# A change to a kernel

A Trainium2 kernel in raw Bass. Each change is traced through the code before it is run; then its result is given, and at the end why.

## The inputs

From the reference program:

~~~python
kernel_name = 'mk_conv_seq_d4_conv_nhwc512_r4_7338f1'
~~~

The reference program's inputs, by name, type and shape:

~~~text
x: float32 [8, 32, 32, 128]
L0_conv_gn_scale: float32 [128]
L0_conv_gn_bias: float32 [128]
L0_conv_w_qkv: float32 [128, 384]
L0_conv_w_out: float32 [128, 128]
L0_conv_b_out: float32 [128]
L1_conv_t: float32 [8]
L1_conv_gn_scale: float32 [128]
L1_conv_gn_bias: float32 [128]
L1_conv_w_qkv: float32 [128, 384]
L1_conv_b_qkv: float32 [384]
L1_conv_w_out: float32 [128, 128]
L1_conv_b_out: float32 [128]
L2_conv_ln_g: float32 [128]
L2_conv_ln_b: float32 [128]
L2_conv_Wq: float32 [128, 128]
L2_conv_bq: float32 [128]
L2_conv_Wk: float32 [128, 128]
L2_conv_bk: float32 [128]
L2_conv_Wv: float32 [128, 128]
L2_conv_bv: float32 [128]
L2_conv_Wp: float32 [128, 128]
L2_conv_bp: float32 [128]
L3_conv_gamma: float32 [128]
L3_conv_beta: float32 [128]
L3_conv_wq: float32 [128, 128]
L3_conv_bq: float32 [128]
L3_conv_wk: float32 [128, 128]
L3_conv_bk: float32 [128]
L3_conv_wv: float32 [128, 128]
L3_conv_bv: float32 [128]
L3_conv_wp: float32 [128, 128]
L3_conv_bp: float32 [128]
~~~

## The kernel

This version passes the check below. Parts that the changes do not touch are left out, as marked.

~~~python
from contextlib import ExitStack
import numpy as np
import concourse.bass as bass
from concourse import mybir
P = 128
IMAGES, TOKENS, CHANNELS = 8, 1024, 128
HEADS, HD = 8, 16
GROUP = 4
KT = TOKENS // P
HALF = TOKENS // 2
QT = KT // 2
LAYERS_WITH_HEADS = 2
HEAD_STAGES = [(0, 0), (0, 1)] + [s for i in range(IMAGES - 2) for s in ((1, i), (0, i + 2))] + [(1, 6), (1, 7)]
FULL_STAGES = [(2, 0), (2, 1)] + [s for i in range(IMAGES - 2) for s in ((3, i), (2, i + 2))] + [(3, 6), (3, 7)]
FULLS_AFTER = {4: 1, 6: 2, 8: 2, 10: 2, 12: 2, 14: 2, 15: 5}
ROUNDS_OF_STAGE = 4
STAGE_SLOTS = KT * ROUNDS_OF_STAGE
ROUNDS = ROUNDS_OF_STAGE * len(HEAD_STAGES)
SLOTS = KT * ROUNDS
TILES = GROUP * KT
PROB_RING = 3
WORK_BANKS = 3
SUMS = 8
HEAD_SCALE = float(HD) ** -0.5
FULL_SCALE = float(CHANNELS) ** -0.5
GN_EPS, LN_EPS = 1e-5, 1e-3
Q_PART = [0, 0, 1]
K_PART = [0, 1, 0]
PARTS = 2
PARTS_RING = 3
STACK = HD * len(Q_PART)
SHIFT = 2
SHIFTS = 2 * SHIFT
ROWS = P // 2
HEAD_PAIRS = HEADS // 2
F32, F32R = mybir.dt.float32, mybir.dt.float32r
ALU = mybir.AluOpType
ACT = mybir.ActivationFunctionType
AX_X = mybir.AxisListType.X
GN_STEPS, LN_STEPS = 8, 8
NO_BANK = ("stats", "apply", "lnstats0", "lnstats1", "lnapply0", "lnapply1")
SMALL = ("gn1", "gn2")
TAKEN_BY_ACT = ("in", "up", "back", "v")
PROJECTIONS = ("k0", "k1", "q0", "q1", "v0", "v1")
SPLIT = ("k0", "k1", "q0", "q1")
HALVES = PROJECTIONS + ("out0", "out1")
NORM = ("stats", "", "gn1", "", "gn2", "", "apply")
NORM_FAST = ("stats", "gn1", "gn2", "apply")
def half_of(name):
    return int(name[-1]) if name[-1] in "01" else 0
def kind_of(name):
    return name if name in ("gn1", "gn2") else name.rstrip("01")
class Plan:
    FIRST_TILES = 40
    def __init__(self):
        self.beats, self.head_beat, self.full_beat = [], {}, {}
        n = 0
        for g in range(len(HEAD_STAGES)):
            for s in range(STAGE_SLOTS):
                self.head_beat[g, s] = len(self.beats)
                self.beats.append(("head", STAGE_SLOTS * g + s))
            for _ in range(KT * FULLS_AFTER.get(g, 0)):
                self.full_beat[n] = len(self.beats)
                self.beats.append(("full", n))
                n += 1
# ... lines 66 to 72 left out
        self.narrow = {c for b, (kind, _) in enumerate(self.beats)
                       if kind == "full" or len(self.tiles.get(b, [])) < 4 for c in self.extra.get(b, []) if c[0] == "chunk" and c[1] in HALVES}
        self.order = self.first()
        for b in range(len(self.beats)):
            self.order += self.beat(b)
        m = self.full_tiles // 2 - 1
# ... lines 79 to 81 left out
    def in_pairs(self, item):
        return (item[0] in ("pair", "scores", "turn") or
                item[0] == "chunk" and item[1] not in NO_BANK + SMALL and item not in self.narrow)
    def in_work(self, item):
        return (item[0] in ("tile", "shift") or item[0] == "chunk" and item[1] not in NO_BANK and
                not self.in_pairs(item))
    def place_remainders(self):
        for n in reversed(range(len(self.order))):
            item = self.order[n]
            if item[0] != "chunk" or item[1] not in SPLIT:
                continue
            at, pairs, works = n + 1, 0, 0
            while at < len(self.order) and self.order[at][0] not in ("tile", "write", "values", "rest"):
                pairs += self.in_pairs(self.order[at])
                works += self.in_work(self.order[at])
# ... lines 97 to 99 left out
            else:
                at += at < len(self.order) and self.order[at][0] == "tile"
            self.order.insert(at, ("rest", *item[1:]))
    def put(self, beat, *items):
        self.extra.setdefault(beat, []).extend(items)
    def h(self, g, slot):
        return self.head_beat[g, 0] + slot
    def f(self, k, t):
        return self.full_beat[KT * k] + t
    def chain(self, beat, layer, image, names):
        for n in names:
            for m in n.split("+") if n else ():
                self.put(beat, ("chunk", m, layer, image))
            beat += 1
        return beat
# ... lines 115 to 129 left out
    def place_chunks(self):
        h, f, put = self.h, self.f, self.put
        one = list(PROJECTIONS)
        two = ["k0+k1+q0+q1", "v0+v1"]
        ln = ["up", "lnstats0", "lnstats1", "lnapply0", "lnapply1", "back"]
        ln_fast = ["up", "lnstats0+lnstats1", "lnapply0+lnapply1", "back"]
        last = IMAGES - 1
        for i in range(IMAGES):
# ... lines 138 to 141 left out
            if i >= 2:
                at = h(g0 - 2, {2: 24, 3: 23, 4: 18}.get(i, 14))
                put(at - (12 if i == 2 else 5), ("load", i))
                at = self.chain(at, 0, i, ["in", "stats", "gn1", "gn2"])
                self.chain(at + (1 if i == 4 else 0), 0, i, ["apply"])
                self.project(h(g0 - 1, 1), 0, i, one)
            self.chain(h(g0, 28), 0, i, ["out0"])
# ... lines 149 to 189 left out
        for b, (kind, _) in enumerate(self.beats):
# ... lines 191 to 225 left out
    STACK_SLOTS = 11
    FULL_BEAT_WEIGHT = 1.1
    DUE_BEFORE = 5
# ... lines 229 to 243 left out
    def tiles_of(self, b):
        groups = []
        for r, n in self.tiles.get(b, []):
            groups.append([("tile", r, n)])
            if n == 3 and r > 0 and ("shift", r - 1) not in self.shifted:
                groups[-1].append(("shift", r - 1))
                self.shifted.add(groups[-1][-1])
        for r, n in self.tiles.get(b - 1, [])[-1:]:
            if n == TILES - 1 and ("shift", r) not in self.shifted:
                groups[:1] = [(groups[0] if groups else []) + [("shift", r)]]
                self.shifted.add(("shift", r))
        return groups
    PATTERNS = {0: "PCPV", 1: "TPCPV", 2: "TPCTPV", 3: "TPCTPTV", 4: "TPCTTPTV"}
    CHUNK_PATTERNS = {0: "PPCV", 1: "TPPCV", 2: "TPTPCV", 3: "TPTPTCV", 4: "TPTCTPTV"}
    def beat(self, b):
        kind, n = self.beats[b]
        groups, extra = self.tiles_of(b), list(self.extra.get(b, []))
        kinds = [self.beats[a][0] if 0 <= a < len(self.beats) else None for a in range(b - 2, b + 3)]
        def take(count):
            taken = sum(groups[:count], [])
            del groups[:count]
            return taken
        if kind == "head":
            r, s = n // KT, n % KT
# ... lines 268 to 280 left out
            chunk = any(c[0] == "chunk" and c[1] not in NO_BANK for c in extra)
            for step in (self.CHUNK_PATTERNS if chunk else self.PATTERNS)[min(4, len(groups))]:
                if step == "P" and pairs:
                    order.append(pairs.pop(0))
# ... lines 285 to 291 left out
            if kinds[3] == "full":
                m = self.beats[b + 1][1]
                order += [("scores", m), ("values", n), ("outputs", r), ("scores", m + 1)]
                groups = self.tiles_of(b + 1)
                order += take(len(groups) - 2) + [("back", r)] + take(2)
            return order
        if kinds[1] == "head":
# ... lines 299 to 309 left out
        if kinds[1] == "full":
            order += self.full_values(n - 1)
        order += take(len(groups)) + extra
        if kinds[3] == "head":
            u = self.beats[b + 2][1]
            order += self.full_values(n)[:QT // 2] + [("pair", 2 * u)]
            order += self.full_values(n)[QT // 2:] + [("pair", 2 * u + 1)]
        return order
    def full_values(self, n):
        return [("pv", n // 2, QT * (n % 2) + k) for k in range(QT)]
    def follows_full(self, u):
        b = self.head_beat[u // STAGE_SLOTS, u % STAGE_SLOTS]
        return b > 0 and self.beats[b - 1][0] == "full"
    def count(self):
        self.bank, self.before, held, n = {}, {}, {}, 0
        self.use, self.takes, self.chunks = {}, {}, []
        self.gn, self.ln, self.roots, self.tile_nth = {}, {}, {}, {}
        self.pairs_before, pairs_held = {}, {}
        self.probs_before, probs_held = {}, {}
        self.outs_before, outs_held = {}, None
        self.tmp_before, tmp_held = {}, None
        ring = 0
        self.half, self.rows_first, self.upper = {}, {}, {}
        for item in self.order:
            kind = item[0]
            if kind == "tile":
                self.tile_nth[item] = len(self.tile_nth)
                rows = item[2] % 2
            if kind == "pair":
                self.rows_first[item] = 1 - rows
# ... lines 340 to 348 left out
                pairs_held[self.half[item]] = item
            if kind == "shift" or kind == "chunk" and item[1] not in NO_BANK:
                self.use[item] = len(self.use)
            if kind == "chunk" and item[1] in SPLIT:
                self.upper[item[1:]] = len(self.upper)
            elif kind in ("shift", "rest") or kind == "chunk" and item[1] not in NO_BANK:
                taken = ("chunk", *item[1:]) if kind == "rest" else item
                self.takes[taken] = sum(self.taker(c) == self.taker(item) for c in self.takes)
            if kind == "chunk" and item[1] == "stats":
                self.gn[item[2:]] = len(self.gn)
            if kind == "chunk" and item[1] == "lnstats0":
                self.ln[item[2:]] = len(self.ln)
            if kind == "chunk" and item[1] in ("gn2", "lnstats1"):
                self.roots[item[2:]] = len(self.roots)
        phase = []
        first = {}
        for b, (kind, n) in enumerate(self.beats):
            if kind == "head":
                phase.append(n)
                if b + 1 == len(self.beats) or self.beats[b + 1][0] == "full":
                    for u in phase:
                        first[u] = phase[0]
                    phase = []
        self.prob = {u: (u - first[u] + 2) % PROB_RING for u in first}
        for b, (kind, n) in enumerate(self.beats):
# ... lines 374 to 386 left out
        for item in self.order:
# ... lines 388 to 391 left out
        for item in self.order:
# ... lines 393 to 401 left out
    def taker(self, item):
        return "act" if item[0] == "chunk" and kind_of(item[1]) in TAKEN_BY_ACT else "dve"
def attention_blocks(nc, x, weights, vectors, averages, out):
    plan = Plan()
    with ExitStack() as ctx:
        def sb(name, shape, dt=F32):
            return ctx.enter_context(nc.sbuf_tensor(name, shape, dt))
        def psum(name, shape, dt=F32):
            return ctx.enter_context(nc.psum_tensor(name, shape, dt))
        def sem(name):
            return ctx.enter_context(nc.semaphore(name))
# ... lines 413 to 440 left out
        stats = sb("stats", [P, KT, nc.vector.BN_STATS_DIM])
        mv = sb("mv", [P, KT, 2])
        gmean = sb("gmean", [P, 1])
        dev = sb("dev", [P, 1])
        var_in = sb("var_in", [P, 1])
        var_eps = sb("var_eps", [P, KT])
        rstd = sb("rstd", [P, KT])
        gscale = sb("gscale", [P, 1])
        gshift = sb("gshift", [P, 2])
        neg_max1 = sb("neg_max1", [P, SUMS])
        sum1 = sb("sum1", [P, SUMS])
# ... lines 452 to 462 left out
        def w_of(layer, n):
            return w[:, (3 * layer + n) * P:(3 * layer + n + 1) * P]
        def w_out(layer, g=0):
            n = 12 + (2 * layer + g if layer < 2 else 2 + layer)
            return w[:, n * P:(n + 1) * P]
        def vec_of(layer, n):
            return vec[:, 5 * layer + n:5 * layer + n + 1]
        pairs = psum("pairs", [P, 2, 2, HALF])
        outs = psum("outs", [P, HALF])
        work = psum("work", [P, WORK_BANKS, HALF])
        k_scratch = nc.dram_tensor("k_scratch", [len(K_PART), HD, HEADS, 2, HALF], F32, kind="Internal").ap()
        q_scratch = nc.dram_tensor("q_scratch", [len(Q_PART), HD, 2, HEADS, HALF], F32, kind="Internal").ap()
# ... lines 475 to 489 left out
        taken_by = {n: sem(f"taken_by_{n}") for n in ("act", "dve")}
        gn_step = sem("gn_step")
        ln_step = sem("ln_step")
        rstd_ready = sem("rstd_ready")
        h_ready = sem("h_ready")
# ... lines 495 to 519 left out
        y_stored = [sem("y0_stored"), sem("y1_stored")]
        def taken(*chunk):
            item = chunk if chunk[0] == "shift" else ("chunk", *chunk)
            return taken_by[plan.taker(item)], plan.takes[item] + 1
        def bank_of(item):
            if item in plan.bank:
                return work[:, plan.bank[item], :]
            both = pairs[:, plan.half[item], :, :]
            return both[:, 0, :] if item[0] == "chunk" and item[1][-1] in "01" else both.rearrange("p a k -> p (a k)")
        def tiles_of(half):
            return slice(QT * half, QT * (half + 1))
        def columns_of(half):
            return slice(HALF * half, HALF * (half + 1))
        def heads_of(r):
            return GROUP // 2 * (r // 2 % 2), r % 2, r // ROUNDS_OF_STAGE % 2
        def h_of(layer, i):
            return h1[:, i % 2, :] if layer == 1 else h[:, :]
        def normed_of(layer, i):
            return tmp_columns if layer == 3 else x0[:, i % 2, :]
        def loaded_image(i):
            return y2[:, 1, :, :] if i == 1 else tmp[:, :, :]
        def image_at(tensor, i):
            return tensor[i].rearrange("(p j) c -> p j c", j=KT)
        def full_stage(n):
            return (n // KT, *FULL_STAGES[n // KT])
        def parts_of(name, layer, i):
            if layer < LAYERS_WITH_HEADS:
                both = parts[:, (4 * plan.head_index[layer, i] + SPLIT.index(name)) % PARTS_RING, :, :]
            else:
                to = q_full if name[0] == "q" else k_full
                both = to[:, plan.full_index[layer, i] % 2, :, columns_of(half_of(name))]
            return both[:, 0, :], both[:, 1, :]
        def bias_of(name, layer):
            return qbias[:, layer:layer + 1] if name[0] == "q" else vec_of(layer, 3)
        def y_done(layer, i, pairs_of_tiles):
            return f_y, QT * plan.full_index[layer, i] + pairs_of_tiles
        def tmp_free(use):
            before = plan.tmp_before[use]
            if before is None:
                return None
            if before[0] == "load":
                return taken("in", 0, before[1])
            if before[0] == "ln":
                return taken("back", 2, before[1])
            return h_ready, plan.gn[3, before[1]] + 1
        with nc.Block() as block:
            @block.sync
            def _(sp):
                def load(i):
                    if i >= 2:
                        sp.wait_ge(*tmp_free(("load", i)))
                    sp.dma_start(loaded_image(i), image_at(x, i)).then_inc(image_loaded[i % 2], 16)
                def write(g, c):
                    n, half, at = SPLIT[c][0], half_of(SPLIT[c]), (4 * g + c) % PARTS_RING
                    sp.wait_ge(*taken(SPLIT[c], *HEAD_STAGES[g]))
                    if g > 0:
                        sp.wait_ge(stacked[n + "0"], 32 * g)
                        sp.wait_ge(stacked[n + "1"], 32 * g)
                    for b, part in enumerate(K_PART if n == "k" else Q_PART):
                        to = k_scratch[b, :, :, half, :] if n == "k" else q_scratch[b, :, half, :, :]
                        to = to.rearrange("r h t -> h r t")
                        sp.dma_start(to, parts[:, at, part, :].bitcast(F32)).then_inc(parts_out[at], 16)
# ... lines 582 to 601 left out
                def shift(r):
                    first, a, i = heads_of(r)
                    sp.wait_ge(*taken("shift", r))
                    for half in range(2):
                        for j in range(SHIFT):
                            at = ROWS * (half + 1) - SHIFT + j
                            row = qs[at:at + 1, i, a, first:first + GROUP // 2, :]
                            part = shift_parts[TILES // 4 * half:TILES // 4 * (half + 1), j, :]
                            sp.dma_start(row.rearrange("o h (n q) -> o (h n) q", n=QT).bitcast(F32),
                                         part.bitcast(F32)).then_inc(shift_in[r % 2], 16)
                def store(m):
                    k, layer, i = full_stage(2 * m)
                    final = k + 1 == len(FULL_STAGES)
                    if layer != 3 or m % 2 == 0 and not final:
                        return
                    tiles = slice(2 * (m % QT) - (0 if final else 2), 2 * (m % QT) + 2)
                    sp.wait_ge(f_y, m + 1)
                    sp.dma_start(image_at(out, i)[:, tiles, :], y2[:, i % 2, tiles, :]
                                 ).then_inc(y_stored[i % 2], 16)
# ... lines 621 to 644 left out
                sp.wait_ge(y_stored[0], 16 * 2 * IMAGES // 2)
                sp.wait_ge(y_stored[1], 16 * (2 * (IMAGES // 2 - 1) + QT))
            @block.gpsimd
            def _(pool):
                def inverse_root(layer, i):
                    n = KT if layer == 2 else 1
                    if layer == 2:
                        pool.wait_ge(ln_step, LN_STEPS * plan.ln[layer, i] + 6)
                    else:
                        pool.wait_ge(*taken("gn2", layer, i))
                    nc.gpsimd.tensor_tensor(rstd[:, 0:n], var_eps[:, 0:n], minus_half[:, 0:n],
                                            ALU.pow).then_inc(rstd_ready, 1)
                def scale_outputs(r):
                    g, half = r // 2 % 2, r % 2
                    pool.wait_ge(o_inverse, r + 1)
                    if r >= ROUNDS_OF_STAGE:
                        pool.wait_ge(o_ready, 2 * (r // ROUNDS_OF_STAGE - 1) + half + 1)
                    inv = o_inv[:, :].unsqueeze(2).to_broadcast([P, HALF // 32, HD])
                    nc.gpsimd.tensor_tensor(o_both[:, half, :, HD * g:HD * (g + 1)], o_turn[:, :, 0:HD], inv,
                                            ALU.mult).then_inc(o_scaled, 1)
                def add_bias(layer, i):
                    if layer == 2:
                        pool.wait_ge(ln_step, LN_STEPS * (plan.ln[layer, i] + 1))
                        to = x2tok[:, :, :]
                    else:
                        pool.wait_ge(*taken("up", 3, i))
                        to = y2[:, i % 2, :, :]
                    if plan.full_index[layer, i] == 0:
                        pool.wait_ge(biases_ready, 1)
                    bias = obias_row[:, layer - 2, :].unsqueeze(1).to_broadcast([P, KT, CHANNELS])
                    nc.gpsimd.tensor_tensor(to, to, bias, ALU.add).then_inc(skip_ready, 1)
                for half in range(2):
                    first = ROWS * half + ROWS // 2
                    nc.gpsimd.memset(k_stack[first:first + ROWS // 2, :].bitcast(F32), 1.0).then_inc(ones_ready, 1)
                    pool.wait_ge(ones_ready, half + 1)
                for item in plan.order:
                    kind = item[0]
                    if kind == "outputs":
                        scale_outputs(item[1])
                    if kind != "chunk":
                        continue
                    name, layer, i = item[1:]
                    if name in ("gn2", "lnstats1"):
                        inverse_root(layer, i)
                    elif name == "lnapply1" or name == "up" and layer == 3:
                        add_bias(layer, i)
            @block.scalar
            def _(act):
                def chunk(item):
                    _, name, layer, i = item
                    kind, half = kind_of(name), half_of(name)
                    if kind == "apply":
                        act.wait_ge(gn_step, GN_STEPS * (plan.gn[layer, i] + 1))
                        nc.scalar.activation(h_of(layer, i), normed_of(layer, i), ACT.Identity,
                                             bias=gshift[:, 1:2], scale=gscale[:, :]).then_inc(h_ready, 1)
                    if kind not in TAKEN_BY_ACT and name not in SPLIT:
                        return
# ... lines 702 to 714 left out
                    elif kind == "back":
                        last = nc.scalar.activation(h[:, :], bank, ACT.Identity,
                                                    bias=vec_of(layer, 1), scale=vec_of(layer, 0))
                    elif kind == "v" and layer < LAYERS_WITH_HEADS:
                        to = v_heads[:, plan.head_index[layer, i] % 2, tiles_of(half), 0:HEADS * (HD + 1)]
# ... lines 720 to 732 left out
                def shift(r):
                    act.wait_ge(bank_full, plan.use["shift", r] + 1)
                    if r > 0:
                        act.wait_ge(shift_in[(r - 1) % 2], 16 * SHIFTS * ((r + 1) // 2))
                    nc.scalar.copy(shift_parts[:, 0, :], bank_of(("shift", r))[0:TILES // 2, 0:P]
                                   ).then_inc(shift_hi, 1)
                def probs_free(use):
                    before = plan.probs_before[use]
                    if before is None:
                        return
                    kind, n = before
                    if kind == "values":
                        act.wait_ge(pv_done, n + 1)
                    elif kind == "turned":
                        act.wait_ge(f_turned, n + 1)
                    elif kind == "pv":
                        act.wait_ge(f_pv, n + 1)
                def exp(t):
                    u, n = t // 2, t % 2
                    if n == 0:
                        probs_free(("exp", u))
                    act.wait_ge(pair_full, t + 1)
                    nc.scalar.activation(probs[:, plan.prob[u], 2 * n:2 * n + 2, :],
                                         pairs[:, plan.half["pair", t], :, :], ACT.Exp,
                                         scale=HEAD_SCALE).then_inc(exp_done, 1)
                def full_exp(n):
                    act.wait_ge(f_max, n + 1)
                    probs_free(("f_exp", n))
                    nc.scalar.activation(p_full[:, n % 2, :], bank_of(("scores", n)), ACT.Exp,
                                         bias=neg_max1[:, n % SUMS:n % SUMS + 1],
                                         accum_out=sum1[:, n % SUMS:n % SUMS + 1]).then_inc(f_exp, 1)
                def full_copy(n):
                    act.wait_ge(f_turned, n + 1)
                    m = n // 2
                    if n % 2 == 0:
                        probs_free(("turn", m))
                    nc.scalar.copy(pT_full[m % 2][:, :, P * (n % 2):P * (n % 2 + 1)],
                                   bank_of(("turn", n)).rearrange("p (k q) -> p k q", q=P)).then_inc(f_copied, 1)
# ... lines 771 to 782 left out
                        full_copy(item[1])
            @block.vector
            def _(dve):
                def chunk(item):
                    _, name, layer, i = item
                    kind, half = kind_of(name), half_of(name)
                    if (layer, i) in plan.gn:
                        step0 = GN_STEPS * plan.gn[layer, i]
                    if (layer, i) in plan.ln:
                        ln_step0 = LN_STEPS * plan.ln[layer, i]
                    if kind == "stats":
                        dve.wait_ge(*taken({0: "in", 1: "out1", 3: "up"}[layer], 0 if layer == 1 else layer, i))
                        for t in range(2):
                            nc.vector.bn_stats(stats[:, t, :], normed_of(layer, i)[:, columns_of(t)]
                                               ).then_inc(gn_step, 1)
                        dve.wait_ge(gn_step, step0 + 2)
                        nc.vector.bn_aggr(mv[:, 0, :], stats[:, 0:2, :]).then_inc(gn_step, 1)
                    elif kind == "gn1":
                        dve.wait_ge(bank_full, plan.use[item] + 1)
                        nc.vector.tensor_copy(gmean[:, :], bank_of(item)[:, 0:1]).then_inc(taken_by["dve"], 1)
                        dve.wait_ge(*taken(name, layer, i))
                        nc.vector.tensor_tensor(dev[:, :], mv[:, 0, 0:1], gmean[:, :], ALU.subtract
                                                ).then_inc(gn_step, 1)
                        dve.wait_ge(gn_step, step0 + 4)
                        nc.vector.scalar_tensor_tensor(var_in[:, :], dev[:, :], dev[:, :], mv[:, 0, 1:2],
                                                       ALU.mult, ALU.add).then_inc(gn_step, 1)
                    elif kind == "gn2":
                        dve.wait_ge(bank_full, plan.use[item] + 1)
                        nc.vector.tensor_scalar(var_eps[:, 0:1], bank_of(item)[:, 0:1], GN_EPS, None, ALU.add
                                                ).then_inc(taken_by["dve"], 1)
                    elif kind == "apply":
                        dve.wait_ge(rstd_ready, plan.roots[layer, i] + 1)
                        if plan.gn[layer, i] > 0:
                            dve.wait_ge(h_ready, plan.gn[layer, i])
                        nc.vector.tensor_tensor(gscale[:, :], rstd[:, 0:1], vec_of(layer, 0), ALU.mult
                                                ).then_inc(gn_step, 1)
                        dve.wait_ge(gn_step, step0 + 6)
                        nc.vector.tensor_tensor(gshift[:, 0:1], gmean[:, :], gscale[:, :], ALU.mult
                                                ).then_inc(gn_step, 1)
                        dve.wait_ge(gn_step, step0 + 7)
                        nc.vector.tensor_tensor(gshift[:, 1:2], vec_of(layer, 1), gshift[:, 0:1], ALU.subtract
                                                ).then_inc(gn_step, 1)
                    elif kind == "lnstats":
                        if half == 0:
                            dve.wait_ge(*taken("up", layer, i))
                        for j in range(QT * half, QT * (half + 1)):
                            last = nc.vector.bn_stats(stats[:, j, :], x2tok[:, j, :])
                        last.then_inc(ln_step, 1)
                        dve.wait_ge(ln_step, ln_step0 + 3 * half + 1)
                        for j in range(QT * half, QT * (half + 1)):
                            last = nc.vector.bn_aggr(mv[:, j, :], stats[:, j, :])
                        last.then_inc(ln_step, 1)
                        dve.wait_ge(ln_step, ln_step0 + 3 * half + 2)
                        nc.vector.tensor_scalar(var_eps[:, tiles_of(half)], mv[:, tiles_of(half), 1],
                                                LN_EPS, None, ALU.add).then_inc(ln_step, 1)
                    elif kind == "lnapply":
                        if half == 0:
                            dve.wait_ge(rstd_ready, plan.roots[layer, i] + 1)
                            if tmp_free(("ln", i)):
                                dve.wait_ge(*tmp_free(("ln", i)))
                        for j in range(QT * half, QT * (half + 1)):
                            last = nc.vector.tensor_scalar(tmp[:, j, :], x2tok[:, j, :], mv[:, j, 0:1],
                                                           rstd[:, j:j + 1], ALU.subtract, ALU.mult)
                        last.then_inc(ln_step, 1)
                    elif kind == "out":
# ... lines 848 to 851 left out
                        nc.vector.scalar_tensor_tensor(x_of[:, i % 2, columns_of(half)], bank_of(item),
                                                       obias[:, layer:layer + 1], x_of[:, i % 2, columns_of(half)],
                                                       ALU.add, ALU.add).then_inc(taken_by["dve"], 1)
                def rest(name, layer, i):
                    upper, to = parts_of(name, layer, i)
                    dve.wait_ge(upper_ready, plan.upper[name, layer, i] + 1)
                    nc.vector.scalar_tensor_tensor(to, bank_of(("chunk", name, layer, i)), bias_of(name, layer),
                                                   upper.bitcast(F32), ALU.add, ALU.subtract
                                                   ).then_inc(taken_by["dve"], 1)
                def shift(r):
                    dve.wait_ge(shift_hi, r + 1)
                    nc.vector.tensor_tensor(shift_parts[:, 1, :], bank_of(("shift", r))[0:TILES // 2, 0:P],
                                            shift_parts[:, 0, :].bitcast(F32), ALU.subtract
                                            ).then_inc(taken_by["dve"], 1)
                def tile_maximum(r, n):
                    t = plan.tile_nth["tile", r, n]
                    dve.wait_ge(tile_full, t + 1)
                    column = TILES // 2 * (n % 2) + n // 2
                    nc.vector.tensor_reduce(part_max[:, r % 2, column:column + 1], bank_of(("tile", r, n)),
                                            AX_X, ALU.max, negate=True).then_inc(tile_max, 1)
                    if n == TILES - 1:
                        dve.wait_ge(tile_max, t + 1)
                        nc.vector.tensor_reduce(neg_max[:, r % 2, :],
                                                part_max[:, r % 2, :].rearrange("p (n a) -> p n a", a=2),
                                                AX_X, ALU.min).then_inc(max_ready, 1)
                def turn_outputs(r):
                    dve.wait_ge(pv_done, KT * (r + 1))
                    if r > 0:
                        dve.wait_ge(o_scaled, r)
                    nc.vector.transpose(o_turn[:, :, :].rearrange("p b c -> p (b c)"), outs[:, :]
                                        ).then_inc(o_turned, 1)
                    dve.wait_ge(o_turned, r + 1)
                    nc.vector.reciprocal(o_inv[:, :], o_turn[:, :, HD]).then_inc(o_inverse, 1)
                def turn_back(r):
                    dve.wait_ge(o_scaled, r + 1)
                    if r > ROUNDS_OF_STAGE:
                        last_out = ("out1", *HEAD_STAGES[r // ROUNDS_OF_STAGE - 1])
                        if r % 2:
                            last_out = ("out0", *HEAD_STAGES[r // ROUNDS_OF_STAGE])
                        dve.wait_ge(bank_full, plan.use["chunk", *last_out] + 1)
                    elif r % 2:
                        dve.wait_ge(bank_full, plan.use["chunk", "out0", *HEAD_STAGES[0]] + 1)
                    nc.vector.transpose(oT[:, :],
                                        o_both[:, r % 2, :, :].rearrange("p b c -> p (b c)")).then_inc(o_ready, 1)
                def full_max(n):
                    dve.wait_ge(f_scores, n + 1)
                    nc.vector.tensor_reduce(neg_max1[:, n % SUMS:n % SUMS + 1],
                                            bank_of(("scores", n)), AX_X, ALU.max, negate=True).then_inc(f_max, 1)
                def full_inverse(n):
                    dve.wait_ge(f_exp, n + 1)
                    nc.vector.reciprocal(inv1[:, n % SUMS:n % SUMS + 1], sum1[:, n % SUMS:n % SUMS + 1]
                                         ).then_inc(f_inv, 1)
                def full_output(m):
# ... lines 905 to 911 left out
                    for j in range(2):
# ... lines 913 to 915 left out
                        last = nc.vector.scalar_tensor_tensor(
                            y2[:, i % 2, t, :], outs[:, P * j:P * (j + 1)],
                            inv1[:, n % SUMS:n % SUMS + 1], skip, ALU.mult, ALU.add)
                    last.then_inc(f_y, 1)
                def zeros(half):
                    first = ROWS * half + ROWS // 2
                    nc.vector.memset(q_stack[first:first + ROWS // 2, :].bitcast(F32), 0.0).then_inc(zeros_ready, 1)
                nc.vector.memset(minus_half[:, :], -0.5)
                dve.wait_ge(vectors_loaded, 16)
                for layer in range(4):
                    scale = 1.0 if layer < LAYERS_WITH_HEADS else FULL_SCALE
                    nc.vector.tensor_scalar(qbias[:, layer:layer + 1], vec_of(layer, 2), scale, None, ALU.mult
                                            ).then_inc(qbias_ready, 1)
                zeros(0)
                for item in plan.order:
# ... lines 931 to 933 left out
                    elif kind == "biases":
# ... lines 935 to 938 left out
                        for layer in (2, 3):
                            nc.vector.tensor_scalar(w_of(layer, 0), w_of(layer, 0), FULL_SCALE, None, ALU.mult
                                                    ).then_inc(scaled_ready, 1)
                        for n, column in enumerate((22, 23, 14, 19)):
# ... lines 943 to 945 left out
                        dve.wait_ge(value_bias, 1)
                        nc.vector.tensor_copy(obias[:, 0:1], vec_of(0, 4))
                        nc.vector.tensor_tensor(obias[:, 1:2], outs[:, 0:1], vec_of(1, 4), ALU.add)
                        nc.vector.tensor_copy(obias_row[:, :, :].rearrange("p l c -> p (l c)"), outs[:, P:3 * P])
                        nc.vector.tensor_copy(turned_weights[:, 0, :], outs[:, 3 * P:4 * P]).then_inc(biases_ready, 1)
# ... lines 951 to 972 left out
            def _(pe):
                def wait_for_bank(item):
                    before = plan.before[item]
                    if before is None:
                        return
                    if before[0] == "tile":
                        pe.wait_ge(tile_max, plan.tile_nth[before] + 1)
                    elif before[0] == "shift":
                        pe.wait_ge(*taken(*before))
                    else:
                        pe.wait_ge(*taken(*before[1:]))
                def turn(bank, blocks, source):
                    for n, j in enumerate(blocks):
                        last = nc.tensor.transpose(bank[:, P * n:P * (n + 1)], source(j), ident)
                    return last
                def chunk(item):
# ... lines 989 to 1000 left out
                    elif kind == "up" and layer == 2:
                        pe.wait_ge(*taken("out1", 1, i))
                        last = turn(bank, range(KT), lambda j: h1[:, i % 2, P * j:P * (j + 1)])
                    elif kind == "up":
                        pe.wait_ge(*y_done(2, i, QT))
                        last = turn(bank, range(KT), lambda j: y2[:, i % 2, j, :])
                    elif kind == "back":
                        pe.wait_ge(ln_step, LN_STEPS * (plan.ln[layer, i] + 1))
                        last = turn(bank, range(KT), lambda j: tmp[:, j, :])
                    elif kind == "gn1":
                        pe.wait_ge(gn_step, GN_STEPS * plan.gn[layer, i] + 3)
                        last = nc.tensor.matmul(bank[:, 0:1], group_avg[layer], mv[:, 0, 0:1],
                                                start=True, stop=True)
                    elif kind == "gn2":
                        pe.wait_ge(gn_step, GN_STEPS * plan.gn[layer, i] + 5)
                        last = nc.tensor.matmul(bank[:, 0:1], group_avg[layer], var_in[:, :],
                                                start=True, stop=True)
                    elif kind in ("q", "k", "v"):
                        if layer == 2:
                            pe.wait_ge(*taken("back", 2, i))
                        else:
                            pe.wait_ge(h_ready, plan.gn[layer, i] + 1)
                        if (layer, i) == (0, 0):
                            pe.wait_ge(weights_loaded, 16)
                        if kind == "v":
                            if (layer, i) == (2, 0):
                                pe.wait_ge(products_kept, 2)
# ... lines 1028 to 1042 left out
                def shift(r):
                    wait_for_bank(("shift", r))
                    pe.wait_ge(max_ready, r + 1)
                    nc.tensor.transpose(bank_of(("shift", r))[0:TILES // 2, 0:P], neg_max[:, r % 2, :], ident
                                        ).then_inc(bank_full, 1)
                def score_tile(r, n):
                    first, a, i = heads_of(r)
                    heads, t, keys, half = first + n // (2 * KT), n // 4 % QT, n // 2 % 2, n % 2
                    rows = slice(ROWS * half, ROWS * (half + 1) - SHIFT)
                    if n == 0:
                        for piece in (("k0", "q0"), ("q1",), ("k1",), ())[r % ROUNDS_OF_STAGE]:
                            pe.wait_ge(stacked[piece], 32 * (r // ROUNDS_OF_STAGE + 1))
                    wait_for_bank(("tile", r, n))
                    nc.tensor.matmul(bank_of(("tile", r, n)), qs[rows, i, a, heads, P * t:P * (t + 1)],
                                     ks[rows, i, keys, heads, :], start=True, stop=True).then_inc(tile_full, 1)
                def wait_for_pairs(item):
                    before = plan.pairs_before[item]
                    if before is None:
                        return
                    if before[0] == "pair":
                        pe.wait_ge(exp_done, before[1] + 1)
                    elif before[0] == "scores":
                        pe.wait_ge(f_exp, before[1] + 1)
                    elif before[0] == "turn":
                        pe.wait_ge(f_copied, before[1] + 1)
                    else:
                        pe.wait_ge(*taken(*before[1:]))
                def pair(t):
                    u, n = t // 2, t % 2
# ... lines 1072 to 1083 left out
                def wait_for_outs(before):
                    if before is None:
                        return
                    if before[0] == "outputs":
                        pe.wait_ge(o_turned, before[1] + 1)
                    else:
                        pe.wait_ge(f_y, before[1] + 1)
# ... lines 1091 to 1106 left out
                def full_scores(n):
                    k, layer, i = full_stage(n)
                    if n % KT == 0:
                        pe.wait_ge(*taken("k1", layer, i))
                        pe.wait_ge(*taken("q1", layer, i))
                    wait_for_pairs(("scores", n))
                    queries = slice(P * (n % KT), P * (n % KT + 1))
# ... lines 1114 to 1120 left out
                def full_turn(n):
                    pe.wait_ge(f_exp, n + 1)
                    wait_for_pairs(("turn", n))
                    turn(bank_of(("turn", n)), range(KT), lambda j: p_full[:, n % 2, P * j:P * (j + 1)]
                         ).then_inc(f_turned, 1)
                def full_values(m, step):
                    at, layer, i = full_stage(2 * m)
                    j = step // QT
                    if step == 0:
                        pe.wait_ge(*taken("v1", layer, i))
                        wait_for_outs(plan.outs_before["pv", m])
                    if step % QT == 0:
# ... lines 1133 to 1177 left out
def kernel(**inputs):
# ... lines 1179 to 1183 left out
    C = CHANNELS
    def by_kind(w):
        return w.reshape(w.shape[0], HEADS, 3, HD).transpose(0, 2, 1, 3).reshape(w.shape[0], 3 * C)
    def padded(w):
        n = w.shape[1]
        rows = np.zeros((HEADS, 2 * HD, n), w.dtype)
        rows[:, :HD] = w.reshape(HEADS, HD, n)
        return rows.reshape(2, P, n).transpose(1, 0, 2).reshape(P, 2 * n)
# ... lines 1192 to 1214 left out
    args = [nc.dram_tensor(n, v.shape, _mybir.dt.from_np(v.dtype), kind="ExternalInput").ap()
            for n, v in arrays.items()]
    out = nc.dram_tensor("out", (IMAGES, TOKENS, C), _mybir.dt.float32, kind="ExternalOutput").ap()
# ... lines 1218 to 1221 left out
~~~

## The check

Each version is built for the chip and then run in the instruction-level simulator with its race detector on. The run must end, and the outputs must be finite and agree with the reference within bounds. A version can fail by a data race, a semaphore race, a deadlock, NaN or inf, wrong values, a read of memory that it has not written, or a refusal by the build. The simulator fills memory that was never written with NaN and refuses most reads of bytes that still belong to an earlier tile.

## Change 1, to the kernel above

~~~diff
--- before.py
+++ after.py
@@ -654,6 +654,27 @@
                         pool.wait_ge(*taken("gn2", layer, i))
                     nc.gpsimd.tensor_tensor(rstd[:, 0:n], var_eps[:, 0:n], minus_half[:, 0:n],
                                             ALU.pow).then_inc(rstd_ready, 1)
+                def deviation(layer, i):
+                    step0 = GN_STEPS * plan.gn[layer, i]
+                    pool.wait_ge(*taken("gn1", layer, i))
+                    nc.gpsimd.tensor_tensor(dev[:, :], mv[:, 0, 0:1], gmean[:, :], ALU.subtract
+                                            ).then_inc(gn_step, 1)
+                    pool.wait_ge(gn_step, step0 + 4)
+                    nc.gpsimd.scalar_tensor_tensor(var_in[:, :], dev[:, :], dev[:, :], mv[:, 0, 1:2],
+                                                   ALU.mult, ALU.add).then_inc(gn_step, 1)
+                def scale_and_shift(layer, i):
+                    step0 = GN_STEPS * plan.gn[layer, i]
+                    pool.wait_ge(rstd_ready, plan.roots[layer, i] + 1)
+                    if plan.gn[layer, i] > 0:
+                        pool.wait_ge(h_ready, plan.gn[layer, i])
+                    nc.gpsimd.tensor_tensor(gscale[:, :], rstd[:, 0:1], vec_of(layer, 0), ALU.mult
+                                            ).then_inc(gn_step, 1)
+                    pool.wait_ge(gn_step, step0 + 6)
+                    nc.gpsimd.tensor_tensor(gshift[:, 0:1], gmean[:, :], gscale[:, :], ALU.mult
+                                            ).then_inc(gn_step, 1)
+                    pool.wait_ge(gn_step, step0 + 7)
+                    nc.gpsimd.tensor_tensor(gshift[:, 1:2], vec_of(layer, 1), gshift[:, 0:1], ALU.subtract
+                                            ).then_inc(gn_step, 1)
                 def scale_outputs(r):
                     g, half = r // 2 % 2, r % 2
                     pool.wait_ge(o_inverse, r + 1)
@@ -684,8 +705,12 @@
                     if kind != "chunk":
                         continue
                     name, layer, i = item[1:]
-                    if name in ("gn2", "lnstats1"):
+                    if name == "gn1":
+                        deviation(layer, i)
+                    elif name in ("gn2", "lnstats1"):
                         inverse_root(layer, i)
+                        if name == "gn2":
+                            scale_and_shift(layer, i)
                     elif name == "lnapply1" or name == "up" and layer == 3:
                         add_bias(layer, i)
             @block.scalar
@@ -800,28 +825,10 @@
                     elif kind == "gn1":
                         dve.wait_ge(bank_full, plan.use[item] + 1)
                         nc.vector.tensor_copy(gmean[:, :], bank_of(item)[:, 0:1]).then_inc(taken_by["dve"], 1)
-                        dve.wait_ge(*taken(name, layer, i))
-                        nc.vector.tensor_tensor(dev[:, :], mv[:, 0, 0:1], gmean[:, :], ALU.subtract
-                                                ).then_inc(gn_step, 1)
-                        dve.wait_ge(gn_step, step0 + 4)
-                        nc.vector.scalar_tensor_tensor(var_in[:, :], dev[:, :], dev[:, :], mv[:, 0, 1:2],
-                                                       ALU.mult, ALU.add).then_inc(gn_step, 1)
                     elif kind == "gn2":
                         dve.wait_ge(bank_full, plan.use[item] + 1)
                         nc.vector.tensor_scalar(var_eps[:, 0:1], bank_of(item)[:, 0:1], GN_EPS, None, ALU.add
                                                 ).then_inc(taken_by["dve"], 1)
-                    elif kind == "apply":
-                        dve.wait_ge(rstd_ready, plan.roots[layer, i] + 1)
-                        if plan.gn[layer, i] > 0:
-                            dve.wait_ge(h_ready, plan.gn[layer, i])
-                        nc.vector.tensor_tensor(gscale[:, :], rstd[:, 0:1], vec_of(layer, 0), ALU.mult
-                                                ).then_inc(gn_step, 1)
-                        dve.wait_ge(gn_step, step0 + 6)
-                        nc.vector.tensor_tensor(gshift[:, 0:1], gmean[:, :], gscale[:, :], ALU.mult
-                                                ).then_inc(gn_step, 1)
-                        dve.wait_ge(gn_step, step0 + 7)
-                        nc.vector.tensor_tensor(gshift[:, 1:2], vec_of(layer, 1), gshift[:, 0:1], ALU.subtract
-                                                ).then_inc(gn_step, 1)
                     elif kind == "lnstats":
                         if half == 0:
                             dve.wait_ge(*taken("up", layer, i))
~~~

### Trace

1. The hunks in order:
   - Hunk 1 adds `deviation` and `scale_and_shift` on gpsimd. They read `mv`, `gmean`, `rstd`, `vec_of`, and write `dev`, `var_in`, `gscale`, `gshift`. They wait on `taken_by["dve"]`, `gn_step`, `rstd_ready`, `h_ready` and increment `gn_step`.
   - Hunk 2 dispatches `deviation` at "gn1", and `scale_and_shift` after `inverse_root` at "gn2".
   - Hunk 3 removes the matching DVE instructions under "gn1" and the whole DVE "apply" branch, with its waits on `rstd_ready`, `h_ready` and `gn_step`.

2. Counts of `gn_step`. Per group the old code added 2 (`bn_stats`), 1 (`bn_aggr`), 2 in gn1 and 3 in apply, which is 8. The new code adds 3 on DVE and 2+3 on gpsimd, again 8. For group 0 the values are DVE 1, 2, 3, then gpsimd 4, 5, 6, 7, 8. For group 5, `step0` is 40 and the values are 41 to 48. The last of 24 groups has `step0` 184 and ends at 192. ACT waits `GN_STEPS * (plan.gn[layer, i] + 1)`, which is 8, 48, 192. The totals fit.

3. Who feeds `deviation`? PE waits `step0 + 3` before the gn1 matmul, so `bn_aggr` has completed. DVE then waits `bank_full` and copies `gmean` with an increment of `taken_by["dve"]`, and gpsimd waits `taken("gn1", layer, i)`. Both `mv` and `gmean` are therefore complete before `dev` is computed. The wait `step0 + 4` covers the read of `dev`. In this group DVE can add nothing between 3 and 8, so within a group each value names one increment.

4. Operand legality. The sources are SBUF `[P, 1]` fp32 views of `mv`, `gmean`, `dev`, `rstd`, `vec`, `gscale` and `gshift`. The PSUM reads, `bank_of(item)[:, 0:1]` in gn1 and gn2, stay on DVE, so the rule of the Trainium skill's PSUM page that GpSimd cannot touch PSUM is kept. `tensor_tensor` is already used on gpsimd. `scalar_tensor_tensor` with a pointer scalar is new there, and the Trainium skill does not say whether it is refused. No printed line shows a refusal.

5. Same-engine hazards on gpsimd. `inverse_root` writes `rstd`, then `scale_and_shift` waits `rstd_ready >= plan.roots + 1` before reading `rstd[:, 0:1]`. gscale to gshift 0 is covered by `step0 + 6`, and gshift 0 to gshift 1 by `step0 + 7`. Each dependent pair has a completion wait.

6. Is `vec` loaded for gpsimd? gpsimd has no printed wait on `vectors_loaded` before this. DVE waits `vectors_loaded` 16 before its item loop, and every `taken("gn1", ...)` comes from an increment in that loop. The load is ordered transitively.

7. Reuse of `gscale` and `gshift`. ACT reads them in its apply and increments `h_ready`. For group 3 gpsimd waits `h_ready >= 3`, so the ACT reads of groups 0 to 2 are over. Group 0 needs none.

8. Reuse of `dev`, `var_in`, `gmean` and `mv` in the next group. The next `bn_aggr` waits `gn_step >= step0' + 2`. That is all 8 of the previous group plus the 2 new ones, so it cannot start before gpsimd has completed everything. gn1 of the next group, which overwrites `gmean`, follows that wait on DVE. `var_in` is rewritten after the PE gn2 matmul of the previous group, since gn2 was taken.

9. Can the two `bn_stats` of the next group add to `gn_step` too early? DVE no longer waits for its own apply. If the next stats could run while gpsimd stands at 5, the value becomes 7 and `pool.wait_ge(gn_step, step0 + 6)` is met by the wrong increment. So the order before each kind of stats matters.
   - Layer 0, i >= 2: stats waits `taken("in", 0, i)`, incremented by ACT. ACT follows `plan.order`; any earlier apply there waits for the full 8. The "in" chunk is one beat before its stats in `chain`, so it should stand behind the previous apply.
   - Layer 3: stats waits `taken("up", 3, i)`, also ACT, by the same route, if "up" follows the previous apply in the order.
   - Layer 1: stats waits `taken("out1", 0, i)`, which is DVE's own. "out1" needs the outputs of the last round of stage g. `turn_outputs` waits `pv_done`, and those values need the exps that ACT issues near the end of stage g. The preceding apply, for example of (0, 3) around slot 23 plus a few beats two stages ahead of its own, sits before those exps. ACT is strict FIFO by the Trainium skill's page on TensorE, so it passed the wait for 8 first.

10. The start: groups (0, 0) and (0, 1). `first` and part of `place_chunks` are left out. If "in" of image 1 stands before the apply of image 0, the stats of image 1 would lean on whatever DVE items stand between. A `rest` between them would close it: it waits `upper_ready`, which needs a projection after `h_ready`. The deciding lines are not printed; this stays open as a possibility only.

11. Removed `rstd_ready` wait on DVE and `var_eps`. gpsimd reads `var_eps[:, 0:1]` in the pow; DVE's next write is gn2 of the next group or `lnstats`. The next gn2 follows the `step0' + 2` wait, so the pow is complete. `lnstats0` waits `taken("up", 2, i)` from ACT, which follows the earlier apply in ACT's order unless the "up" was moved before it. The same question covers `mv` against `var_in`: the chains already share `mv`, `stats` and `rstd`, so an LN chain between stats and gn1, or between gn2 and apply, would already have broken the old code. A gap between gn1 and gn2 is not shown.

12. Deadlock. gpsimd at gn1 waits DVE's copy, which waits PE's matmul, which waits `bn_aggr`; all stand at or before the same item. At gn2 it waits `h_ready` for groups already applied. `outputs` items later in the order wait behind this, but nothing in gn1 or gn2 printed waits for a later `o_scaled`. ACT's apply comes after gn2 in the order. No cycle forms.

13. Port contention between DVE and gpsimd on SBUF costs time only; the operands are one element wide.

14. Weighing. Counts, data waits and reuse close on printed lines. The riskiest new access is the shared `gn_step`: DVE's next `bn_stats` increments against gpsimd's waits at `step0 + 6` and `step0 + 7`. ACT's `act.wait_ge(gn_step, GN_STEPS * (plan.gn[layer, i] + 1))` ahead of the next "in" or "up" closes it wherever the order is printed. The start of the schedule leaves a semaphore race possible. The forecast is a pass, with that race as the main alternative.

Verdict before the run: it passes the check (chance of passing: 64 in 100).

### Result

The version was refused by the build.

~~~text
ValueError: I-1101: Engine Pool is invalid for TensorScalarPtr instruction. Must be DVE. A scalar_tensor_tensor runs only on the Vector engine (DVE), and the compiler refuses the program. Use nc.vector.scalar_tensor_tensor
  line 1225, in kernel: attention_blocks(nc, *args, out)
  line 647, in attention_blocks: @block.gpsimd
  line 709, in _: deviation(layer, i)
  line 663, in deviation: nc.gpsimd.scalar_tensor_tensor(var_in[:, :], dev[:, :], dev[:, :], mv[:, 0, 1:2],
~~~

## Trying a fix

The build rejects one instruction on the Pool engine, reported as TensorScalarPtr and raised at line 663 from `deviation` at line 709: `nc.gpsimd.scalar_tensor_tensor`, which writes `var_in`. The change moved it from DVE, the only engine that runs it. Step 4 saw the move but reached no decision. The other added Pool computations are `tensor_tensor`, a call Pool already made, and no other printed line has the slip. The repair returns the fused square-and-add to DVE, as increment 5 of `gn_step`, after Pool's `dev` as increment 4. Two Pool `tensor_tensor` calls would also do, but a completion step between them would renumber the later waits. With less DVE waiting than before, the next group's stats could also add to `gn_step` during Pool's steps 6 to 8, so DVE now waits for all earlier groups first.

~~~diff
--- before.py
+++ after.py
@@ -656,11 +656,7 @@
                                             ALU.pow).then_inc(rstd_ready, 1)
                 def deviation(layer, i):
-                    step0 = GN_STEPS * plan.gn[layer, i]
                     pool.wait_ge(*taken("gn1", layer, i))
                     nc.gpsimd.tensor_tensor(dev[:, :], mv[:, 0, 0:1], gmean[:, :], ALU.subtract
                                             ).then_inc(gn_step, 1)
-                    pool.wait_ge(gn_step, step0 + 4)
-                    nc.gpsimd.scalar_tensor_tensor(var_in[:, :], dev[:, :], dev[:, :], mv[:, 0, 1:2],
-                                                   ALU.mult, ALU.add).then_inc(gn_step, 1)
                 def scale_and_shift(layer, i):
                     step0 = GN_STEPS * plan.gn[layer, i]
@@ -817,4 +813,6 @@
                         ln_step0 = LN_STEPS * plan.ln[layer, i]
                     if kind == "stats":
+                        if step0 > 0:
+                            dve.wait_ge(gn_step, step0)
                         dve.wait_ge(*taken({0: "in", 1: "out1", 3: "up"}[layer], 0 if layer == 1 else layer, i))
                         for t in range(2):
@@ -826,4 +824,7 @@
                         dve.wait_ge(bank_full, plan.use[item] + 1)
                         nc.vector.tensor_copy(gmean[:, :], bank_of(item)[:, 0:1]).then_inc(taken_by["dve"], 1)
+                        dve.wait_ge(gn_step, step0 + 4)
+                        nc.vector.scalar_tensor_tensor(var_in[:, :], dev[:, :], dev[:, :], mv[:, 0, 1:2],
+                                                       ALU.mult, ALU.add).then_inc(gn_step, 1)
                     elif kind == "gn2":
                         dve.wait_ge(bank_full, plan.use[item] + 1)
~~~

The fused instruction is back on DVE, and each group still adds 8: DVE gives 1 to 3, Pool 4, DVE 5 and Pool 6 to 8. The wait at `step0 + 4` needs only earlier order items and the `gmean` copy, so no cycle should form. The stats wait keeps groups apart. What remains is `var_eps`: an `lnstats0` soon after an apply may overwrite it unordered against Pool's power, if its "up" came before that apply. That makes a pass likely, not certain. Chance of passing: 80 in 100.

The patched version passed the check.

The pass confirms that returning the one instruction to DVE cures the refusal; the patched version was not run on a chip. Four of the five moved computations stay on Pool. The price is a DVE wait for Pool's `dev`. The wait before the statistics was a guess at left-out order, and no run tested it alone, so its need is not proven. The `var_eps` overwrite in the forecast raised no report. The patch adds no wait against it, and whether the schedule ever places an `lnstats0` there rests on left-out lines.

## Why change 1 failed

The deciding rule comes from the build's message: a `scalar_tensor_tensor` runs on the Vector engine alone. Semaphores and data play no part in this refusal. Before the change the same operation stood as `nc.vector.scalar_tensor_tensor`, on the engine that has it, and that choice of engine was its protection.

On a chip. The build refuses this version, so no program exists and nothing reaches a chip.

The trace in hindsight. Step 4 went wrong. It noted that `scalar_tensor_tensor` "is new there" and then closed on "No printed line shows a refusal", taking the absence of a printed refusal as permission. In the printed code before the change Pool computes with `tensor_tensor` and `memset`, and every `scalar_tensor_tensor` is on `nc.vector`. That contrast does not prove the refusal, but it made this the riskiest item, and step 14 did not rank it.

Step 9's early `bn_stats` increments are not settled by either result, since the first version was never simulated and the patched version orders them with `dve.wait_ge(gn_step, step0)`.

Step 11 argued that an LN chain between stats and gn1, or gn2 and apply, "would already have broken the old code". That does not cover Pool's new read of `mv`. Its remark that a gap between gn1 and gn2 "is not shown" is false: `NORM = ("stats", "", "gn1", "", "gn2", "", "apply")` leaves an empty beat there. With the change alone, DVE could go on after the `gmean` copy to an `lnstats` placed between gn1 and gn2, whose `bn_aggr` writes `mv[:, j, :]`, and its `up` wait does not name that read. Whether the order ever places one there rests on left-out lines. So step 14 was wrong to say that reuse closes "on printed lines". The patched version closes this in any order: DVE waits `step0 + 4`, after Pool's read, and makes the second read of `mv` itself.

To carry over. When a change moves an instruction from `nc.vector` to `nc.gpsimd`, check that Pool has that very operation, not only that its operands lie in SBUF; `scalar_tensor_tensor` is refused there while `tensor_tensor` is accepted.
